# A change to a kernel

A Trainium2 kernel in raw Bass. Each change is traced through the code before it is run; then its result is given, and at the end why.

## The inputs

From the reference program:

~~~python
kernel_name = 'mk_conv_preact_d2_conv_nchw32_r4_a6f6dc'
_drawn_inputs = setup_inputs
def setup_inputs(seed: int=0):
    np.random.seed(seed)
    _w = jnp.asarray
    def _rec_inputs():
        import jax
        import jax.numpy as jnp
        _gk = jax.random.key(seed)
        x = -0.0003482 + 1 * jax.random.normal(jax.random.fold_in(_gk, 1), (16, 32, 48, 48), jnp.float32)
        return x
    x = _rec_inputs()
    def _L0_conv_setup():
        import jax, jax.numpy as jnp
        import numpy as np
        K = 9
        PAD = 4
        N_OUT, C_IN = (32, 32)
        def _gaussian_kernels(weight, k):
            sx, sy = (weight[..., 0], weight[..., 1])
            rad = weight[..., 2] / 180.0 * jnp.pi
            c, s = (jnp.cos(rad), jnp.sin(rad))
            sx2, sy2 = (sx * sx, sy * sy)
            a = c * c * sx2 + s * s * sy2
            b = c * s * (sx2 - sy2)
            d = s * s * sx2 + c * c * sy2
            det = a * d - b * b
            ia, ib, id_ = (d / det, -b / det, a / det)
            ax = jnp.arange(k, dtype=jnp.float32) - k // 2
            xx = ax[None, :]
            yy = ax[:, None]
            q = ia[..., None, None] * (xx * xx) + 2.0 * ib[..., None, None] * (xx * yy) + id_[..., None, None] * (yy * yy)
            ker = jnp.exp(-0.5 * q)
            return ker / jnp.sum(ker, axis=(-2, -1), keepdims=True)
        key = jax.random.key(seed)
        k1, k2, k3, k4, k5 = jax.random.split(key, 5)
        x = jax.random.normal(k1, (16, C_IN, 48, 48), jnp.float32)
        sx = jax.random.uniform(k2, (N_OUT, C_IN), jnp.float32, 0.2, 4.0)
        sy = jax.random.uniform(k3, (N_OUT, C_IN), jnp.float32, 0.2, 4.0)
        th = jax.random.uniform(k4, (N_OUT, C_IN), jnp.float32, 0.0, 2.0 * np.pi)
        weight = jnp.stack([sx, sy, th], axis=-1)
        bias = jax.random.normal(k5, (N_OUT,), jnp.float32) * 0.01
        return {'x': x, 'weight': weight, 'bias': bias}
    _L0_conv_all = _L0_conv_setup()
    _L0_conv_in = {k: v for k, v in _L0_conv_all.items() if k in ('weight', 'bias')}
    del _L0_conv_all
    def _L1_conv_setup():
        import jax, jax.numpy as jnp
        import numpy as np
        key = jax.random.key(seed)
        k1, k2 = jax.random.split(key)
        x = jax.random.normal(k1, (8, 32, 63, 63), dtype=jnp.float32)
        weight = jax.random.normal(k2, (32, 32, 5, 5), dtype=jnp.float32)
        return {'x': x, 'weight': weight}
    _L1_conv_all = _L1_conv_setup()
    _L1_conv_in = {k: v for k, v in _L1_conv_all.items() if k in ('weight',)}
    del _L1_conv_all
    return {'x': x, 'L0_conv_weight': _L0_conv_in['weight'], 'L0_conv_bias': _L0_conv_in['bias'], 'L1_conv_weight': _L1_conv_in['weight']}
def setup_inputs(seed=0):
    import zlib
    import numpy as np
    out = dict(_drawn_inputs(seed))
    spreads = {}
    factors = {'L0_conv_bias': 8.0}
    for name, (base, spread) in spreads.items():
        noise = np.random.default_rng([zlib.crc32(name.encode()), seed]).standard_normal(out[name].shape)
        drawn = base * np.exp(spread * noise) if base else spread * noise
        out[name] = jnp.asarray(drawn.astype(out[name].dtype))
    for name, factor in factors.items():
        out[name] = (out[name] * factor).astype(out[name].dtype)
    return out
~~~

## The kernel

This version passes the check below. Parts that the changes do not touch are left out, as marked.

~~~python
from contextlib import ExitStack
import numpy as np
import concourse.bass as bass
from concourse import mybir
ALU = mybir.AluOpType
ACT = mybir.ActivationFunctionType
AX_X, AX_XY = mybir.AxisListType.X, mybir.AxisListType.XY
F32 = mybir.dt.float32
F16 = mybir.dt.float16
BF16 = mybir.dt.bfloat16
I32 = mybir.dt.int32
RMAX = bass.bass_isa.ReduceOp.max
P = 128
B, C, H, W = 16, 32, 48, 48
RB = P // C
T = H // RB
IMG = 2
NP = B // IMG
PAIR = T * IMG * W
GROUPS = 16
N_GROUP = (C // GROUPS) * H * W
U = W // 3
OUTN = T * IMG * U
STREAMS = (1, 2, 0, 3, 4)
K1, K2 = 9, 5
PAD1 = 4
G1, G2 = 3, 2
GROUP_ORDER = (1, 0, 2)
KB1, KB2 = 3, 2
U1, U2 = U + G1 - 1, U + G2 - 1
W1 = 3 * (U1 - 1) + 5
W2 = W + 4
R1, R2 = T * IMG, (T + 1) * IMG
X_SCALE = 64.0
W_SCALE = 4096.0
OUT_FACTORS = (-1 / 2, 1 / 6, -1 / 6, 1 / 2, 1 / 6, 1 / 3, 2 / 3, 1.0)
EPS = 1e-5
ROUND = 12582912.0
TWO_PI = 6.2831850
NF = len(OUT_FACTORS)
NE = KB1 * RB
SPOS = {j: i + 1 for i, j in enumerate((3, 1, 2, 0, 4))}
PRESUM = (1, 2, 0, 4)
W2SRC = (5, 6, 0, 11, 0)
W2COUNT = (2, 4, 6, 8, 9)
SMALL = 10
WARMING = 13
XDMA, ZDMA = RB, 6
def table_constants():
    kr = np.arange(P)[:, None] // C
    e = np.arange(NE)[None, :]
    yy = (RB * (e // RB) - e % RB + kr - PAD1).astype(np.float32)
    mask = np.where(np.abs(yy) <= PAD1, 0.0, -1e30).astype(np.float32)
    grp = (np.arange(P) % C) // (C // GROUPS)
    gm = (grp[:, None] == grp[None, :]).astype(np.float32) / np.float32(N_GROUP)
    fac = np.tile(np.array(OUT_FACTORS) / (X_SCALE * W_SCALE), (P, 1))
    return np.concatenate([yy, yy * yy, mask, gm, fac], axis=1).astype(np.float32)
def build(nc, x, w0, bias, w1, tables, out):
    with ExitStack() as ctx:
        def sb(name, shape, dt=F32):
            return ctx.enter_context(nc.sbuf_tensor(name, shape, dt))
        def sem(name):
            return ctx.enter_context(nc.semaphore(name))
        X = sb("X", [P, NP * PAIR])
        P1 = sb("P1", [P, R1, W1])
        Z = sb("Z", [P, R2, W])
        P2 = sb("P2", [P, R2, W2])
        pre = {1: sb("pre1", [P, 4, R1 * U1]), 2: sb("pre2", [P, 4, R2 * U2])}
        s32 = {1: sb("s32_1", [P, 5, R1 * U1]), 2: sb("s32_2", [P, 5, R2 * U2])}
        hi = {1: sb("hi1", [P, 5, R1, U1], F16), 2: sb("hi2", [P, 5, R2, U2], F16)}
        lo = {1: sb("lo1", [P, 5, R1, U1], F16), 2: sb("lo2", [P, 5, R2, U2], F16)}
        wh = {1: sb("wh1", [P, 5, G1 * KB1 * P], F16), 2: sb("wh2", [P, 5, G2 * KB2 * P], F16)}
        wl = {1: sb("wl1", [P, 5, G1 * KB1 * P], F16), 2: sb("wl2", [P, 5, G2 * KB2 * P], F16)}
        m1b = {1: sb("m1b1", [P, OUTN]), 2: sb("m1b2", [P, OUTN])}
        psum_ = {1: sb("ps1", [P, OUTN]), 2: sb("ps2", [P, OUTN])}
        pdif = {1: sb("pd1", [P, OUTN]), 2: sb("pd2", [P, OUTN])}
        bias_c = {1: sb("bias1", [P, 1]), 2: sb("bias2", [P, 1])}
        warm = sb("warm", [P, 1])
        junk = sb("junk", [P, 2, T * W], BF16)
        sums = {1: sb("sums1", [P, 4]), 2: sb("sums2", [P, 4])}
        mom = {1: sb("mom1", [P, 2, IMG]), 2: sb("mom2", [P, 2, IMG])}
        msq = {1: sb("msq1", [P, IMG]), 2: sb("msq2", [P, IMG])}
# ... lines 83 to 91 left out
        factor_t = tab[:, 3 * NE + P:]
        osc = {1: factor_t, 2: sb("osc2", [P, NF])}
        prm = sb("prm", [P, C, 3])
        turn = sb("turn", [P, 2, C])
# ... lines 96 to 103 left out
        ca = pre[2][:, :, 0:NE * C]
        def ca_rows(k):
            return ca[:, k - 1, :].rearrange("p (e o) -> p e o", o=C)
        ak = sb("ak", [P, 4, C])
        arg = sb("arg", [P, K1, NE * C])
        ker = arg
        gt = sb("gt", [P, 5, G1 * NE * C])
        ksg = sb("ksg", [P, G1, C])
        ksum = sb("ksum", [P, C])
        krec = sb("krec", [P, C])
        rs = sb("rs", [P, C])
        NW2 = KB2 * RB
        stage = sb("stage", [P, C, NW2 * K2])
        g2t = sb("g2t", [P, 8, NW2, C])
        wmax = sb("wmax", [P, 1])
        wall = sb("wall", [P, 1])
        wclamp = sb("wclamp", [P, 1])
        wpow = sb("wpow", [P, 1], I32)
        winv = sb("winv", [P, 1], I32)
        wsc = sb("wsc", [P, 1])
        banks = ctx.enter_context(nc.psum_tensor("banks", [P, 8, 512], F32))
        BANK = {1: (0, 1, 2, 3, 4), 2: (5, 6, 0, 1, 2)}
        BANK_LAST = (5, 6, 0, 3, 4)
        STAT = {1: banks[:, 7, 0:4], 2: banks[:, 7, 4:8]}
        x_loaded = sem("x_loaded")
        tab_loaded = sem("tab_loaded")
        prm_loaded = sem("prm_loaded")
        bias_loaded = sem("bias_loaded")
        stage_loaded = sem("stage_loaded")
        z_loaded = sem("z_loaded")
        stored = sem("stored")
        pads_zero = sem("pads_zero")
        stage_zero = sem("stage_zero")
        consts_set = sem("consts_set")
        sums_done = {1: sem("sums1_done"), 2: sem("sums2_done")}
        plain_sums = sem("plain_sums")
        stat_mm = {1: sem("stat1_mm"), 2: sem("stat2_mm")}
        small = {1: sem("small1"), 2: sem("small2")}
        std_done = {1: sem("std1_done"), 2: sem("std2_done")}
        norm_done = {1: sem("norm1_done"), 2: sem("norm2_done")}
        pre_done = {1: sem("pre1_done"), 2: sem("pre2_done")}
        s_done = {1: sem("s1_done"), 2: sem("s2_done")}
        hi_done = {1: sem("hi1_done"), 2: sem("hi2_done")}
        lo_done = {1: sem("lo1_done"), 2: sem("lo2_done")}
        conv_mm = {1: sem("conv1_mm"), 2: sem("conv2_mm")}
        m1_read = {1: sem("m1_read1"), 2: sem("m1_read2")}
        mid_done = {1: sem("mid1_done"), 2: sem("mid2_done")}
        res_done = {1: sem("res1_done"), 2: sem("res2_done")}
        out_done = {1: sem("out1_done"), 2: sem("out2_done")}
        dve_w = sem("dve_w")
        pool_w = sem("pool_w")
# ... lines 155 to 163 left out
        wmax_done = sem("wmax_done")
        def pair(n):
            return X[:, bass.ds(n * PAIR, PAIR)]
        def image(n, i):
            return pair(n).rearrange("p (t m x) -> p t m x", t=T, m=IMG)[:, :, i, :]
        def cols(n, v):
            return pair(n).rearrange("p (r u v) -> p (r u) v", u=U, v=3)[:, :, v]
        USED = {1: {0: (1, U1), 1: (1, U1 - 1), 2: (1, U1 - 1), 3: (0, U1), 4: (0, U1 - 1)},
                2: {0: (0, U2), 1: (0, U2), 2: (0, U2), 3: (0, U2), 4: (0, U2 - 1)}}
        NU = {1: U1, 2: U2}
        def dcol(c, k, j):
            lo_, hi_ = USED[c][j]
            return (P1 if c == 1 else P2)[:, :, 3 * lo_ + k:3 * (hi_ - 1) + k + 1:3]
        def tiles(buf, c, i, j):
            lo_, hi_ = USED[c][j]
            return buf[c][:, i, :].rearrange("p (r u) -> p r u", u=NU[c])[:, :, lo_:hi_]
        def half(buf, c, j):
            lo_, hi_ = USED[c][j]
            if j == 3 and c == 1:
                lo_, hi_ = 1, U1 - 1
            return buf[c][:, j, :, lo_:hi_]
        def full(c, j):
            if j == 3 and c == 1:
                return tiles(s32, 1, 3, 1)
            return tiles(s32, c, j, j)
        def tap2(k):
            return stage[:, :, :].rearrange("p o (e j) -> p e o j", j=K2)[:, :, :, K2 - 1 - k]
        def W2PARTS(j):
            return {0: ((0, tap2(0)), (1, tap2(3))),
                    1: ((0, g2t[:, 1, :, :]), (1, g2t[:, 2, :, :])),
                    2: ((0, g2t[:, 3, :, :]), (1, g2t[:, 4, :, :])),
                    3: ((0, g2t[:, 7, :, :]), (1, g2t[:, 6, :, :])),
                    4: ((0, tap2(2)),)}[j]
        def tap(k):
            return ker[:, :, :].rearrange("p (g k) e -> p g k e", k=3)[:, :, k, :]
        def per_row(v):
            return v.unsqueeze(2).to_broadcast([P, NE, C])
        def per_chan(v):
            return v.unsqueeze(1).to_broadcast([P, NE, C])
        centre = arg[:, PAD1, :].rearrange("p (e o) -> p e o", o=C)
        def gtv(i):
            return gt[:, i, :].rearrange("p (g e) -> p g e", g=G1)
        def per_output(v, rows):
            return v[:, :].unsqueeze(1).to_broadcast([P, rows, C])
        PADDED2 = ((1, 1 + W, 1, 0, W, 1), (0, W2, W2 - 1, 1, 3, 1), (W + 1, W + 3, 1, W - 2, W - 4, -1))
        block = ctx.enter_context(nc.Block())
        def wait(eng, s, v):
            if isinstance(v, int) and v <= 0:
                return
            eng.wait_ge(s, v)
        MARK = {}
        def pre_sum(nce, eng, c, n, i):
            j = PRESUM[i]
            a, b, op = ((1, 2, ALU.add), (1, 2, ALU.subtract), (0, 2, ALU.subtract), (4, 2, ALU.subtract))[i]
            if i == 0:
                eng.wait_ge(norm_done[c], IMG * (n + 1))
                wait(eng, s_done[c], 5 * n)
            nce.tensor_tensor(tiles(pre, c, i, j), dcol(c, a, j), dcol(c, b, j), op).then_inc(pre_done[c], 1)
        def addressed(eng):
            eng.nop(nofuse=True)
            eng.wait_ge(consts_set, 1)
        @block.sync
        def _(sp):
            def rows(dram, n):
                return dram[bass.ds(n * IMG, IMG)].rearrange("m c (t k) x -> k c t m x", k=RB)
            def load(n):
                for k in range(RB):
                    dst = pair(n)[k * C:(k + 1) * C].rearrange("p (t m x) -> p t m x", t=T, m=IMG)
                    sp.dma_start(dst, rows(x, n)[k]).then_inc(x_loaded, 16)
            def store(n):
                sp.wait_ge(out_done[2], 5 * n + 5)
                for i in range(IMG):
                    dst = out[bass.ds(n * IMG + i, 1)].rearrange("m c (t k) x -> (m k) c t x", k=RB)
                    sp.dma_start(dst, image(n, i)).then_inc(stored, 16)
            def shift(n):
                RW = IMG * W
                zf = Z[:, :, :].rearrange("p r x -> p (r x)")
                src = pair(n)
                sp.wait_ge(out_done[1], 5 * n + 5)
                wait(sp, norm_done[2], n)
                sp.dma_start(zf[C:P, 0:PAIR], src[0:P - C, :]).then_inc(z_loaded, 16)
                sp.dma_start(zf[0:C, RW:RW + PAIR], src[P - C:P, :]).then_inc(z_loaded, 16)
                ends = ((0, 0, 1), (1, T, H - 2), (2, T, H - 3), (3, T, 2))
                for k, t, r in ends:
                    kr, tr = r % RB, r // RB
                    sp.dma_start(zf[k * C:(k + 1) * C, t * RW:(t + 1) * RW],
                                 src[kr * C:(kr + 1) * C, tr * RW:(tr + 1) * RW]).then_inc(z_loaded, 16)
            PER = XDMA * 16
            for k in range(2):
                sp.dma_start(prm[k * C:(k + 1) * C], w0.rearrange("o c j -> c o j")).then_inc(prm_loaded, 16)
            load(0)
            sp.wait_ge(stage_zero, 1)
            for k in range(RB):
                sp.dma_start(stage[k * C:(k + 1) * C, :, k * K2:k * K2 + K2 * K2],
                             w1.rearrange("o c i j -> c o (i j)")).then_inc(stage_loaded, 16)
            for k in range(RB):
                sp.dma_start(bias_c[1][k * C:(k + 1) * C, :], bias.rearrange("(o i) -> o i", i=1)).then_inc(bias_loaded, 16)
            sp.wait_ge(x_loaded, PER)
            load(1)
            sp.wait_ge(x_loaded, 2 * PER)
            load(2)
            def step(n, prefetch, last=False):
                if prefetch:
                    sp.wait_ge(x_loaded, PER * (n + 3))
                    load(n + 3)
                if not last:
                    shift(n)
                if not (isinstance(n, int) and n == 0):
                    store(n - 1)
            step(0, True)
            step(1, True)
            with sp.Fori(2, NP - 3) as n:
                step(n, True)
            step(NP - 3, False)
            step(NP - 2, False)
            step(NP - 1, False)
            step(NP, False, last=True)
            sp.wait_ge(stored, 16 * IMG * NP)
        @block.vector
        def _(dve):
            count = [0]
            def done(ins):
                count[0] += 1
                ins.then_inc(dve_w, 1)
            def stage_end():
                dve.wait_ge(dve_w, count[0])
            tt, ts, stt = nc.vector.tensor_tensor, nc.vector.tensor_scalar, nc.vector.scalar_tensor_tensor
            def angles():
                dve.wait_ge(prm_loaded, 16 * RB)
                done(ts(turn[:, 0, :], prm[:, :, 2], 1.0 / 360.0, None, ALU.mult))
                done(ts(turn[:, 1, :], prm[:, :, 2], 1.0 / 360.0, 0.25, ALU.mult, ALU.add))
                stage_end()
                done(ts(rnd[:, :, :], turn[:, :, :], ROUND, None, ALU.add))
                stage_end()
                done(ts(rnd2[:, :, :], rnd[:, :, :], -ROUND, None, ALU.add))
                stage_end()
                done(tt(frac[:, :, :], turn[:, :, :], rnd2[:, :, :], ALU.subtract))
                MARK["angle"] = count[0]
            def covariance():
                mul = ALU.mult
                done(tt(wq[:, 0, :], prm[:, :, 0], prm[:, :, 0], mul))
                done(tt(wq[:, 1, :], prm[:, :, 1], prm[:, :, 1], mul))
                dve.wait_ge(sin_done, 1)
                done(tt(scq[:, :, :], sc[:, :, :], sc[:, :, :], mul))
                done(tt(q[:, 0, :], sc[:, 0, :], sc[:, 1, :], mul))
                stage_end()
                done(tt(q[:, 1, :], scq[:, 1, :], wq[:, 0, :], mul))
                done(tt(q[:, 2, :], scq[:, 0, :], wq[:, 1, :], mul))
                done(tt(q[:, 3, :], scq[:, 0, :], wq[:, 0, :], mul))
                done(tt(q[:, 4, :], scq[:, 1, :], wq[:, 1, :], mul))
                done(tt(q[:, 5, :], wq[:, 0, :], wq[:, 1, :], ALU.subtract))
                stage_end()
                done(tt(q[:, 6, :], q[:, 1, :], q[:, 2, :], ALU.add))
                done(tt(q[:, 7, :], q[:, 3, :], q[:, 4, :], ALU.add))
                done(tt(q[:, 8, :], q[:, 0, :], q[:, 5, :], mul))
                stage_end()
                done(tt(q[:, 9, :], q[:, 6, :], q[:, 7, :], mul))
                done(tt(q[:, 10, :], q[:, 8, :], q[:, 8, :], mul))
                stage_end()
                done(tt(q[:, 11, :], q[:, 9, :], q[:, 10, :], ALU.subtract))
                stage_end()
                done(nc.vector.reciprocal(q[:, 12, :], q[:, 11, :]))
                stage_end()
                done(stt(q[:, 13, :], q[:, 7, :], -0.5, q[:, 12, :], mul, mul))
                done(tt(q[:, 14, :], q[:, 8, :], q[:, 12, :], mul))
                done(stt(q[:, 15, :], q[:, 6, :], -0.5, q[:, 12, :], mul, mul))
                stage_end()
                MARK["quadratic"] = count[0]
            def exponents():
                mul = ALU.mult
                dve.wait_ge(tab_loaded, 16)
                done(tt(centre, per_row(yy2_t), per_chan(q[:, 15, :]), mul))
                for k in range(1, 5):
                    done(ts(ak[:, k - 1, :], q[:, 13, :], float(k * k), None, mul))
                stage_end()
                done(tt(centre, centre, per_row(mask_t), ALU.add))
                stage_end()
                MARK["centre"] = count[0]
                for k in range(1, 4):
                    done(tt(ca_rows(k), centre, per_chan(ak[:, k - 1, :]), ALU.add))
                stage_end()
                dve.wait_ge(exponents_pool, 2)
                btf = bt[:, :, :].rearrange("p e o -> p (e o)")
                taps = iter(range(K1))
                def next_exponent():
                    t = next(taps, None)
                    if t == PAD1:
                        t = next(taps)
                    if t is not None:
                        k = t - PAD1
                        done(stt(arg[:, t, :], btf, float(k), ca[:, abs(k) - 1, :], mul, ALU.add))
                        if t % 3 == 2:
                            MARK["exponents", t // 3] = count[0]
                small_stats(1, 0, fill=next_exponent)
                for _ in range(K1):
                    next_exponent()
            def kernel_group(g):
                dve.wait_ge(even_done, g + 1)
                done(tt(gtv(1)[:, g], gtv(0)[:, g], tap(1)[:, g], ALU.add))
                stage_end()
                done(nc.vector.tensor_reduce(ksg[:, g, :], gtv(1)[:, g].rearrange("p (r o) -> p o r", o=C), AX_X, ALU.add))
                stage_end()
                if g > 0:
                    done(tt(ksum[:, :], ksg[:, 0, :] if g == 1 else ksum[:, :], ksg[:, g, :], ALU.add))
            def kernel_scale():
                stage_end()
                done(nc.vector.reciprocal(krec[:, :], ksum[:, :]))
                stage_end()
            def scaled(j, g, src):
                dst = gtv(j)[:, g].rearrange("p (r o) -> p r o", o=C)
                done(stt(dst, src[:, g].rearrange("p (r o) -> p r o", o=C), W_SCALE, per_output(krec, NE), ALU.mult, ALU.mult))
                MARK["scaled", j, g] = count[0]
            def scale_stream1():
                for g in GROUP_ORDER:
                    scaled(1, g, gtv(1))
                done(ts(rs[:, :], krec[:, :], W_SCALE, None, ALU.mult))
            def kernel_stream2():
                for g in GROUP_ORDER:
                    done(tt(gtv(2)[:, g], tap(1)[:, g], gtv(0)[:, g], ALU.subtract))
                for i, g in enumerate(GROUP_ORDER):
                    if i == 0:
                        stage_end()
                    scaled(2, g, gtv(2))
            def kernel_stream0():
                for g in GROUP_ORDER:
                    scaled(0, g, tap(0))
            def kernel_stream3():
                done(stt(gtv(4), tap(1), 2.0, tap(0), ALU.mult, ALU.add))
                stage_end()
                done(stt(gtv(3), tap(2), 4.0, gtv(4), ALU.mult, ALU.add))
                stage_end()
                MARK["free", 4] = count[0]
                for g in GROUP_ORDER:
                    scaled(3, g, gtv(3))
            def layer2_largest():
                dve.wait_ge(stage_loaded, 16 * RB)
                done(nc.vector.tensor_reduce(wmax[:, :], stage[:, :, :].rearrange("p o e -> p (o e)"), AX_X, ALU.max,
                                             apply_absolute_value=True))
                MARK["largest2"] = count[0]
# ... lines 403 to 414 left out
            def low_layer2():
                m = 0
                for k in range(5):
                    j = STREAMS[k]
                    dve.wait_ge(pool_w, W2SRC[k])
                    for g, src in W2PARTS(j):
                        m += 1
                        dve.wait_ge(wh2_done, m)
                        sl = slice(g * NW2 * C, (g + 1) * NW2 * C)
                        stt(wl[2][:, j, sl].rearrange("p (e o) -> p e o", o=C), src, wsc[:, 0:1],
                            wh[2][:, j, sl].rearrange("p (e o) -> p e o", o=C), ALU.mult, ALU.subtract).then_inc(wl2_done, 1)
            def small_stats(c, n, fill=lambda: None):
                dve.wait_ge(stat_mm[c], n + 1)
                wait(dve, norm_done[c], IMG * n)
                nc.vector.tensor_copy(mom[c][:, :, :].rearrange("p a b -> p (a b)"), STAT[c]).then_inc(small[c], 1)
                mean, ex2 = mom[c][:, 0, :], mom[c][:, 1, :]
                at = SMALL * n
                fill()
                dve.wait_ge(small[c], at + 1)
                stt(msq[c][:, :], mean, -1.0, mean, ALU.mult, ALU.mult).then_inc(small[c], 1)
                fill()
                dve.wait_ge(small[c], at + 2)
# ... lines 437 to 445 left out
                dve.wait_ge(small[c], at + 5)
                stt(msq[c][:, :], vare[c][:, :], 1.0 / (X_SCALE * X_SCALE), rcp[c][:, :], ALU.mult, ALU.mult).then_inc(small[c], 1)
                fill()
                dve.wait_ge(small[c], at + 6)
# ... lines 450 to 457 left out
                dve.wait_ge(small[c], at + 9)
                stt(gof[c][:, :], mean, -1.0, gsc[c][:, :], ALU.mult, ALU.mult).then_inc(small[c], 1)
            def last_plain_sums():
                dve.wait_ge(out_done[1], 5 * NP)
                dve.wait_ge(stat_mm[2], NP - 1)
                for i in range(IMG):
                    nc.vector.tensor_reduce(sums[2][:, i:i + 1], image(NP - 1, i), AX_XY, ALU.add).then_inc(plain_sums, 1)
            def last_normalise():
                n, i = NP - 1, IMG - 1
                dve.wait_ge(small[2], SMALL * NP)
                dve.wait_ge(z_loaded, ZDMA * 16 * NP)
                dve.wait_ge(pre_done[2], 4 * n)
                src = Z[:, :, :].rearrange("p (t m) x -> p t m x", m=IMG)[:, :, i, :]
                dst = P2[:, :, :].rearrange("p (t m) x -> p t m x", m=IMG)[:, :, i, :]
                for d0, d1, ds_, s0, s1, ss in PADDED2:
                    ins = ts(dst[:, :, d0:d1:ds_], src[:, :, s0:s1:ss], gsc[2][:, i:i + 1], gof[2][:, i:i + 1],
                             ALU.mult, ALU.add)
                ins.then_inc(norm_done[2], 1)
            def stream3(c, n):
                dve.wait_ge(norm_done[c], IMG * (n + 1))
                wait(dve, lo_done[c], 5 * n)
                tt(tiles(s32, c, 3, 3), dcol(c, 3, 3), dcol(c, 1, 3), ALU.subtract).then_inc(s_done[c], 1)
            def make_stream(c, n, i):
                j = PRESUM[i]
                dve.wait_ge(pre_done[c], 4 * n + i + 1)
                if i == 0:
                    dve.wait_ge(s_done[c], 5 * n + 1)
                a, t_, dst = tiles(s32, c, 3, j), tiles(pre, c, i, j), tiles(s32, c, j, j)
                if j == 1:
                    tt(dst, a, t_, ALU.subtract).then_inc(s_done[c], 1)
                elif j == 2:
                    stt(dst, t_, 3.0, a, ALU.mult, ALU.add).then_inc(s_done[c], 1)
                elif j == 0:
                    stt(dst, t_, 2.0, a, ALU.mult, ALU.add).then_inc(s_done[c], 1)
                else:
                    stt(dst, a, -2.0, t_, ALU.mult, ALU.add).then_inc(s_done[c], 1)
            def low_half(c, n, k):
                j = STREAMS[k]
                dve.wait_ge(hi_done[c], 5 * n + k + 1)
                tt(half(lo, c, j), full(c, j), half(hi, c, j), ALU.subtract).then_inc(lo_done[c], 1)
            def own_stream(c, n, i):
                pre_sum(nc.vector, dve, c, n, i)
                make_stream(c, n, i)
            def product(c, k, last=False):
                return banks[:, BANK_LAST[k] if last else BANK[c][k], 0:OUTN]
            def middle(c, n):
                dve.wait_ge(conv_mm[c], 5 * n + 2)
                dve.wait_ge(m1_read[c], n + 1)
                wait(dve, res_done[c], 3 * n)
                stt(psum_[c][:, :], product(c, 1), osc[c][:, 1:2], m1b[c][:, :], ALU.mult, ALU.add).then_inc(mid_done[c], 1)
                stt(pdif[c][:, :], product(c, 1), osc[c][:, 2:3], m1b[c][:, :], ALU.mult, ALU.add).then_inc(mid_done[c], 1)
            def add_m0(c, n):
                dve.wait_ge(conv_mm[c], 5 * n + 3)
                dve.wait_ge(res_done[c], 3 * n + 1)
                stt(cols(n, 0), product(c, 2), osc[c][:, 3:4], cols(n, 0), ALU.mult, ALU.add).then_inc(out_done[c], 1)
            def add_m3(c, n, last=False):
                dve.wait_ge(conv_mm[c], 5 * n + 4)
                dve.wait_ge(res_done[c], 3 * n + 3)
                stt(cols(n, 1), product(c, 3, last), osc[c][:, 5:6], cols(n, 1), ALU.mult, ALU.add).then_inc(out_done[c], 1)
                stt(cols(n, 2), product(c, 3, last), osc[c][:, 6:7], cols(n, 2), ALU.mult, ALU.add).then_inc(out_done[c], 1)
                dve.wait_ge(out_done[c], 5 * n + 1)
                stt(cols(n, 0), product(c, 3, last), osc[c][:, 4:5], cols(n, 0), ALU.mult, ALU.add).then_inc(out_done[c], 1)
            def add_m4(c, n, last=False):
                dve.wait_ge(conv_mm[c], 5 * n + 5)
                dve.wait_ge(out_done[c], 5 * n + 3)
                stt(cols(n, 2), product(c, 4, last), osc[c][:, 7:8], cols(n, 2), ALU.mult, ALU.add).then_inc(out_done[c], 1)
            angles()
            covariance()
            exponents()
            kernel_group(0)
            stream3(1, 0)
            own_stream(1, 0, 0)
            kernel_group(1)
            kernel_group(2)
            kernel_scale()
            scale_stream1()
            low_half(1, 0, 0)
            make_stream(1, 0, 1)
            kernel_stream2()
            low_half(1, 0, 1)
            kernel_stream0()
            make_stream(1, 0, 2)
            low_half(1, 0, 2)
            kernel_stream3()
            make_stream(1, 0, 3)
            low_half(1, 0, 3)
            low_half(1, 0, 4)
            middle(1, 0)
            small_stats(1, 1)
            layer2_largest()
            dve.wait_ge(consts_set, 1)
            def streams_ahead(c, n):
                stream3(c, n)
                make_stream(c, n, 0)
                make_stream(c, n, 1)
                low_half(c, n, 0)
                make_stream(c, n, 2)
                low_half(c, n, 1)
                make_stream(c, n, 3)
            def streams_alone(c, n):
                stream3(c, n)
                own_stream(c, n, 0)
                own_stream(c, n, 1)
                low_half(c, n, 0)
                own_stream(c, n, 2)
                low_half(c, n, 1)
                own_stream(c, n, 3)
            def layer1_streams(n):
                stream3(1, n)
                for i in range(4):
                    make_stream(1, n, i)
            def low_halves(c, n, ks):
                for k in ks:
                    low_half(c, n, k)
            def first_step():
                stream3(1, 1)
                for i in range(4):
                    own_stream(1, 1, i)
                low_half(1, 1, 0)
                layer2_scale()
                add_m0(1, 0)
                add_m3(1, 0)
                add_m4(1, 0)
                low_half(1, 1, 1)
                small_stats(1, 2)
                low_halves(1, 1, range(2, 5))
                small_stats(2, 0)
                middle(1, 1)
                low_layer2()
            def second_step():
                add_m0(1, 1)
                streams_ahead(2, 0)
                add_m3(1, 1)
                low_half(2, 0, 2)
                small_stats(1, 3)
                add_m4(1, 1)
                low_halves(2, 0, range(3, 5))
                middle(2, 0)
                stream3(1, 2)
                make_stream(1, 2, 0)
                make_stream(1, 2, 1)
                add_m0(2, 0)
                low_half(1, 2, 0)
                make_stream(1, 2, 2)
                make_stream(1, 2, 3)
                low_half(1, 2, 1)
                small_stats(2, 1)
                add_m3(2, 0)
                low_halves(1, 2, range(2, 5))
                add_m4(2, 0)
            def step(n, ahead=True):
                streams_ahead(2, n - 1)
                low_halves(2, n - 1, range(2, 5))
                middle(1, n)
                add_m0(1, n)
                if ahead:
                    small_stats(1, n + 2)
                add_m3(1, n)
                add_m4(1, n)
                layer1_streams(n + 1)
                middle(2, n - 1)
                low_halves(1, n + 1, range(5))
                add_m0(2, n - 1)
                small_stats(2, n)
                add_m3(2, n - 1)
                add_m4(2, n - 1)
            def last_steps():
                n = NP - 1
                streams_ahead(2, n - 1)
                low_halves(2, n - 1, range(2, 5))
                middle(1, n)
                add_m0(1, n)
                add_m3(1, n)
                add_m4(1, n)
                last_plain_sums()
                small_stats(2, n)
                last_normalise()
                middle(2, n - 1)
                streams_alone(2, n)
                add_m0(2, n - 1)
                low_half(2, n, 2)
                add_m3(2, n - 1)
                low_half(2, n, 3)
                middle(2, n)
                low_half(2, n, 4)
                add_m4(2, n - 1)
                add_m0(2, n)
                add_m3(2, n, last=True)
                add_m4(2, n, last=True)
            first_step()
            second_step()
            with dve.Fori(2, NP - 2) as n:
                step(n)
            step(NP - 2, ahead=False)
            last_steps()
        @block.scalar
        def _(act):
            for k in range(2, RB):
                act.dma_start(prm[k * C:(k + 1) * C], w0.rearrange("o c j -> c o j")).then_inc(prm_loaded, 16)
            act.dma_start(tab[:, :], tables).then_inc(tab_loaded, 16)
            def channel_sums(c, n, shared=False):
                if c == 1:
                    act.wait_ge(x_loaded, 16 * XDMA * (n + 1))
                else:
                    act.wait_ge(out_done[1], 5 * n + 5)
                wait(act, stat_mm[c], n)
                waste = junk[:, c - 1, :].rearrange("p (t x) -> p t x", t=T)
                first_i = IMG if shared else 0
                for i in range(first_i, 2 * IMG):
                    wait(act, sums_done[c], 2 * IMG * n + i - first_i)
                    addressed(act)
                    nc.scalar.activation(waste, image(n, i % IMG), (ACT.Identity, ACT.Square)[i // IMG],
                                         accum_out=sums[c][:, i:i + 1]).then_inc(sums_done[c], 1)
            def standard_deviation(c, n):
                act.wait_ge(small[c], SMALL * n + 4)
                nc.scalar.activation(std[c][:, :], vare[c][:, :], ACT.Sqrt,
                                     scale=1.0 / (X_SCALE * X_SCALE)).then_inc(std_done[c], 1)
            def normalise1(n):
                act.wait_ge(small[1], SMALL * (n + 1))
                wait(act, s_done[1], 5 * n)
                wait(act, pre_done[1], 4 * n)
                act.wait_ge(pads_zero, 1)
                addressed(act)
                for i in range(IMG):
                    dst = P1[:, :, :].rearrange("p (t m) x -> p t m x", m=IMG)[:, :, i, PAD1:PAD1 + W]
                    nc.scalar.activation(dst, image(n, i), ACT.Identity, bias=gof[1][:, i:i + 1],
                                         scale=gsc[1][:, i:i + 1]).then_inc(norm_done[1], 1)
            def normalise2(n, shared=False):
                act.wait_ge(small[2], SMALL * (n + 1))
                act.wait_ge(z_loaded, ZDMA * 16 * (n + 1))
                wait(act, s_done[2], 5 * n)
                wait(act, pre_done[2], 4 * n)
                for i in range(IMG - 1 if shared else IMG):
                    src = Z[:, :, :].rearrange("p (t m) x -> p t m x", m=IMG)[:, :, i, :]
                    dst = P2[:, :, :].rearrange("p (t m) x -> p t m x", m=IMG)[:, :, i, :]
                    for d0, d1, ds_, s0, s1, ss in PADDED2:
                        ins = nc.scalar.activation(dst[:, :, d0:d1:ds_], src[:, :, s0:s1:ss], ACT.Identity,
                                                   bias=gof[2][:, i:i + 1], scale=gsc[2][:, i:i + 1])
                    ins.then_inc(norm_done[2], 1)
            def high_half(c, n, k):
                j = STREAMS[k]
                act.wait_ge(s_done[c], 5 * n + SPOS[j])
                wait(act, conv_mm[c], 5 * n + k + 1 - 5)
                nc.scalar.copy(half(hi, c, j), full(c, j)).then_inc(hi_done[c], 1)
            def read_m1(c, n):
                act.wait_ge(conv_mm[c], 5 * n + 1)
                wait(act, mid_done[c], 2 * n)
                nc.scalar.activation(m1b[c][:, :], banks[:, BANK[c][0], 0:OUTN], ACT.Identity,
                                     bias=bias_c[c][:, 0:1], scale=osc[c][:, 0:1]).then_inc(m1_read[c], 1)
            def high_kernel(k):
                j = STREAMS[k]
# ... lines 709 to 744 left out
            high_half(1, 0, 4)
            act.wait_ge(bias_loaded, 16 * RB)
            read_m1(1, 0)
            standard_deviation(1, 1)
            high_kernel(4)
            def high_halves(c, n, ks):
                for k in ks:
                    high_half(c, n, k)
            def first_step():
                normalise1(1)
                channel_sums(1, 2)
                high_halves(1, 1, range(5))
                high_layer2()
                standard_deviation(1, 2)
                channel_sums(2, 0)
                standard_deviation(2, 0)
                read_m1(1, 1)
            def second_step():
                normalise2(0)
                normalise1(2)
                channel_sums(1, 3)
                high_halves(2, 0, range(5))
                standard_deviation(1, 3)
                read_m1(2, 0)
                channel_sums(2, 1)
                high_halves(1, 2, range(5))
                standard_deviation(2, 1)
            def step(n, ahead=True):
                normalise2(n - 1)
                normalise1(n + 1)
                high_halves(2, n - 1, range(2))
                read_m1(1, n)
                high_halves(2, n - 1, range(2, 5))
                if ahead:
                    channel_sums(1, n + 2)
                    standard_deviation(1, n + 2)
                channel_sums(2, n)
                read_m1(2, n - 1)
                high_halves(1, n + 1, range(5))
                standard_deviation(2, n)
# ... lines 785 to 803 left out
        def _(pool):
# ... lines 805 to 809 left out
            def done(ins):
                count[0] += 1
                ins.then_inc(pool_w, 1)
            def stage_end():
                pool.wait_ge(pool_w, count[0])
            def exponent_terms():
                pool.wait_ge(tab_loaded, 16)
                pool.wait_ge(dve_w, MARK["quadratic"])
                tt(bt[:, :, :], per_row(yy_t), per_chan(q[:, 14, :]), ALU.mult).then_inc(exponents_pool, 1)
                pool.wait_ge(dve_w, MARK["centre"])
                tt(ca_rows(4), centre, per_chan(ak[:, 3, :]), ALU.add).then_inc(exponents_pool, 1)
            def even_taps(g):
                pool.wait_ge(exp_done, g + 1)
                tt(gtv(0)[:, g], tap(0)[:, g], tap(2)[:, g], ALU.add).then_inc(even_done, 1)
            def layer2_taps12():
                pool.wait_ge(stage_loaded, 16 * RB)
                done(tt(g2t[:, 0, :, :], tap2(0), tap2(2), ALU.add))
                done(tt(g2t[:, 2, :, :], tap2(3), tap2(4), ALU.add))
# ... lines 828 to 832 left out
            def layer2_taps3a():
                stage_end()
                done(tt(g2t[:, 5, :, :], g2t[:, 7, :, :], tap2(0), ALU.add))
# ... lines 836 to 844 left out
            def pre_sums(c, n):
                for i in range(4):
                    pre_sum(nc.gpsimd, pool, c, n, i)
            def scale_stream4():
                pool.wait_ge(dve_w, MARK["free", 4])
                for g in range(G1):
                    src = tap(2)[:, g, :].rearrange("p (e o) -> p e o", o=C)
                    ins = tt(gtv(4)[:, g, :].rearrange("p (e o) -> p e o", o=C), src, per_output(rs, NE), ALU.mult)
                ins.then_inc(stream4_scaled, 1)
# ... lines 854 to 865 left out
            def residual(c, n):
                for i, (v, src) in enumerate(((0, psum_), (1, pdif), (2, psum_))):
                    if i == 0:
# ... lines 869 to 871 left out
                        else:
                            pool.wait_ge(z_loaded, ZDMA * 16 * (n + 1))
                            shared = isinstance(n, int) and n == NP - 1
                            pool.wait_ge(sums_done[2], 2 * IMG * (n + 1) - (IMG if shared else 0))
                            if shared:
                                pool.wait_ge(plain_sums, IMG)
                    if i == 1:
                        pool.wait_ge(mid_done[c], 2 * n + 2)
                    addressed(pool)
                    tt(cols(n, v), cols(n, v), src[c][:, :], ALU.add).then_inc(res_done[c], 1)
            exponent_terms()
            layer2_taps12()
# ... lines 884 to 898 left out
            nc.gpsimd.partition_all_reduce(wall[:, :], wmax[:, :], P, RMAX).then_inc(wmax_done, 1)
            def step(n, prep, first=False, last=False):
                early = isinstance(n, int) and n < 2
                if early:
                    residual(1, n)
                if first:
                    layer2_taps3b()
                if not first and not last:
                    pre_sums(2, n - 1)
                if not last and not early:
                    residual(1, n)
                if prep and not first:
                    pre_sums(1, n + 1)
                if not first:
                    residual(2, n - 1)
# ... lines 914 to 920 left out
        def _(pe):
            KB = {1: KB1, 2: KB2}
            G = {1: G1, 2: G2}
            def stats(c, n, shared=False):
                pe.wait_ge(sums_done[c], 2 * IMG * (n + 1) - (IMG if shared else 0))
                if shared:
                    pe.wait_ge(plain_sums, IMG)
                nc.tensor.matmul(STAT[c], group_t, sums[c][:, :], start=True, stop=True).then_inc(stat_mm[c], 1)
            def spans(c, j, g, b):
                if c == 2:
# ... lines 931 to 935 left out
                return rows_out, rows_in, (u0, u1)
            def conv_stream(c, n, k, first=False, final=False):
                j = STREAMS[k]
                groups = 1 if (c == 2 and j == 4) else G[c]
# ... lines 940 to 944 left out
                for part, (wbuf, xbuf) in enumerate(parts):
# ... lines 946 to 951 left out
                    for i, (g, b) in enumerate(steps):
# ... lines 953 to 957 left out
                        ins = nc.tensor.matmul(dst[:, o0:o1, u0:u1], wbuf[c][:, j, at:at + P],
                                               xbuf[c][:, j, i0:i1, g + u0:g + u1],
                                               start=(part == 0 and i == 0),
                                               stop=(part == 2 and i == len(steps) - 1))
                ins.then_inc(conv_mm[c], 1)
            def bank_free(c, n, k, final=False):
                if c == 1:
                    if k < 3:
                        wait(pe, out_done[2], 5 * (n - 2) + (1, 4, 5)[k])
                        if isinstance(n, int) and n == 1:
                            pe.wait_ge(*((m1_read[1], 1), (mid_done[1], 2), (out_done[1], 1))[k])
                    else:
                        wait(pe, out_done[1], 5 * (n - 1) + (4, 5)[k - 3])
                elif k == 0:
                    wait(pe, m1_read[2], n)
                elif k == 1:
                    wait(pe, mid_done[2], 2 * n)
                elif final and k == 2:
                    pe.wait_ge(out_done[2], 5 * (n - 1) + 1)
                elif final:
                    pe.wait_ge(out_done[1], 5 * n + k + 1)
                elif k == 2:
                    pe.wait_ge(m1_read[1], n + 2)
                elif k == 3:
                    pe.wait_ge(mid_done[1], 2 * (n + 2))
                else:
                    pe.wait_ge(out_done[1], 5 * (n + 1) + 1)
            def step(n, prep, ahead, first=False, last=False):
                early = isinstance(n, int) and n < 2
                if not last:
                    for k in range(5):
                        bank_free(1, n, k)
                        conv_stream(1, n, k, first)
                        if k == 2 and first:
                            stats(1, 1)
                        if k == 1 and isinstance(n, int) and n == 1:
                            stats(2, 0)
                        if k == (4 if early else 3) and ahead:
                            stats(1, n + 2)
                if not first:
                    for k in range(5):
                        if isinstance(n, int) and n == 1:
                            parts = W2COUNT[k]
                            pe.wait_ge(wh2_done, parts)
                            pe.wait_ge(wl2_done, parts)
                        bank_free(2, n - 1, k, final=last)
                        conv_stream(2, n - 1, k, final=last)
                        if not last and k == (4 if early else 2 if prep else 0):
                            stats(2, n, shared=not prep)
# ... lines 1007 to 1018 left out
def kernel(x, L0_conv_weight, L0_conv_bias, L1_conv_weight):
# ... lines 1020 to 1029 left out
    args = [nc.dram_tensor(f"in_{k}", a.shape, mybir.dt.from_np(a.dtype), kind="ExternalInput").ap()
            for k, a in arrays.items()]
    out = nc.dram_tensor("out", (B, C, H, W), F32, kind="ExternalOutput").ap()
# ... lines 1033 to 1036 left out
~~~

## The check

Each version is built for the chip and then run in the instruction-level simulator with its race detector on. The run must end, and the outputs must be finite and agree with the reference within bounds. A version can fail by a data race, a semaphore race, a deadlock, NaN or inf, wrong values, a read of memory that it has not written, or a refusal by the build. The simulator fills memory that was never written with NaN and refuses most reads of bytes that still belong to an earlier tile.

## Change 1, to the kernel above

~~~diff
--- before.py
+++ after.py
@@ -45,7 +45,7 @@
 W2COUNT = (2, 4, 6, 8, 9)
 SMALL = 10
 WARMING = 13
-XDMA, ZDMA = RB, 6
+XDMA, ZDMA = IMG, 6
 def table_constants():
     kr = np.arange(P)[:, None] // C
     e = np.arange(NE)[None, :]
@@ -224,17 +224,18 @@
             eng.wait_ge(consts_set, 1)
         @block.sync
         def _(sp):
-            def rows(dram, n):
-                return dram[bass.ds(n * IMG, IMG)].rearrange("m c (t k) x -> k c t m x", k=RB)
+            def dram_image(dram, n, i):
+                return dram[bass.ds(n * IMG + i, 1)].rearrange("m c (t k) x -> (m k) c t x", k=RB)
             def load(n):
-                for k in range(RB):
-                    dst = pair(n)[k * C:(k + 1) * C].rearrange("p (t m x) -> p t m x", t=T, m=IMG)
-                    sp.dma_start(dst, rows(x, n)[k]).then_inc(x_loaded, 16)
-            def store(n):
-                sp.wait_ge(out_done[2], 5 * n + 5)
                 for i in range(IMG):
-                    dst = out[bass.ds(n * IMG + i, 1)].rearrange("m c (t k) x -> (m k) c t x", k=RB)
-                    sp.dma_start(dst, image(n, i)).then_inc(stored, 16)
+                    sp.dma_start(image(n, i), dram_image(x, n, i)).then_inc(x_loaded, 16)
+            def store(n, last=False):
+                for i in range(IMG):
+                    if last:
+                        sp.wait_ge(out_done[2], 5 * n + 1 + 4 * (i + 1))
+                    elif i == 0:
+                        sp.wait_ge(out_done[2], 5 * n + 5)
+                    sp.dma_start(dram_image(out, n, i), image(n, i)).then_inc(stored, 16)
             def shift(n):
                 RW = IMG * W
                 zf = Z[:, :, :].rearrange("p r x -> p (r x)")
@@ -269,7 +270,7 @@
                 if not last:
                     shift(n)
                 if not (isinstance(n, int) and n == 0):
-                    store(n - 1)
+                    store(n - 1, last)
             step(0, True)
             step(1, True)
             with sp.Fori(2, NP - 3) as n:
@@ -498,8 +499,8 @@
             def own_stream(c, n, i):
                 pre_sum(nc.vector, dve, c, n, i)
                 make_stream(c, n, i)
-            def product(c, k, last=False):
-                return banks[:, BANK_LAST[k] if last else BANK[c][k], 0:OUTN]
+            def product(c, k):
+                return banks[:, BANK[c][k], 0:OUTN]
             def middle(c, n):
                 dve.wait_ge(conv_mm[c], 5 * n + 2)
                 dve.wait_ge(m1_read[c], n + 1)
@@ -510,17 +511,31 @@
                 dve.wait_ge(conv_mm[c], 5 * n + 3)
                 dve.wait_ge(res_done[c], 3 * n + 1)
                 stt(cols(n, 0), product(c, 2), osc[c][:, 3:4], cols(n, 0), ALU.mult, ALU.add).then_inc(out_done[c], 1)
-            def add_m3(c, n, last=False):
+            def add_m3(c, n):
                 dve.wait_ge(conv_mm[c], 5 * n + 4)
                 dve.wait_ge(res_done[c], 3 * n + 3)
-                stt(cols(n, 1), product(c, 3, last), osc[c][:, 5:6], cols(n, 1), ALU.mult, ALU.add).then_inc(out_done[c], 1)
-                stt(cols(n, 2), product(c, 3, last), osc[c][:, 6:7], cols(n, 2), ALU.mult, ALU.add).then_inc(out_done[c], 1)
+                stt(cols(n, 1), product(c, 3), osc[c][:, 5:6], cols(n, 1), ALU.mult, ALU.add).then_inc(out_done[c], 1)
+                stt(cols(n, 2), product(c, 3), osc[c][:, 6:7], cols(n, 2), ALU.mult, ALU.add).then_inc(out_done[c], 1)
                 dve.wait_ge(out_done[c], 5 * n + 1)
-                stt(cols(n, 0), product(c, 3, last), osc[c][:, 4:5], cols(n, 0), ALU.mult, ALU.add).then_inc(out_done[c], 1)
-            def add_m4(c, n, last=False):
+                stt(cols(n, 0), product(c, 3), osc[c][:, 4:5], cols(n, 0), ALU.mult, ALU.add).then_inc(out_done[c], 1)
+            def last_output():
+                n, f = NP - 1, osc[2]
+                m3, m4 = (banks[:, BANK_LAST[k], 0:OUTN].rearrange("p (t m u) -> p t m u", m=IMG, u=U) for k in (3, 4))
+                dve.wait_ge(conv_mm[2], 5 * n + 4)
+                dve.wait_ge(res_done[2], 3 * NP)
+                for i in range(IMG):
+                    y = [image(n, i)[:, :, v::3] for v in range(3)]
+                    for v, col in ((2, 6), (1, 5), (0, 4)):
+                        if v == 0:
+                            dve.wait_ge(out_done[2], 5 * n + 1)
+                        stt(y[v], m3[:, :, i, :], f[:, col:col + 1], y[v], ALU.mult, ALU.add).then_inc(out_done[2], 1)
+                    dve.wait_ge(conv_mm[2], 5 * NP)
+                    dve.wait_ge(out_done[2], 5 * n + 1 + 4 * i + 1)
+                    stt(y[2], m4[:, :, i, :], f[:, 7:8], y[2], ALU.mult, ALU.add).then_inc(out_done[2], 1)
+            def add_m4(c, n):
                 dve.wait_ge(conv_mm[c], 5 * n + 5)
                 dve.wait_ge(out_done[c], 5 * n + 3)
-                stt(cols(n, 2), product(c, 4, last), osc[c][:, 7:8], cols(n, 2), ALU.mult, ALU.add).then_inc(out_done[c], 1)
+                stt(cols(n, 2), product(c, 4), osc[c][:, 7:8], cols(n, 2), ALU.mult, ALU.add).then_inc(out_done[c], 1)
             angles()
             covariance()
             exponents()
@@ -642,8 +657,7 @@
                 low_half(2, n, 4)
                 add_m4(2, n - 1)
                 add_m0(2, n)
-                add_m3(2, n, last=True)
-                add_m4(2, n, last=True)
+                last_output()
             first_step()
             second_step()
             with dve.Fori(2, NP - 2) as n:
@@ -656,18 +670,24 @@
                 act.dma_start(prm[k * C:(k + 1) * C], w0.rearrange("o c j -> c o j")).then_inc(prm_loaded, 16)
             act.dma_start(tab[:, :], tables).then_inc(tab_loaded, 16)
             def channel_sums(c, n, shared=False):
-                if c == 1:
+                if c == 1 and not (isinstance(n, int) and n == 0):
                     act.wait_ge(x_loaded, 16 * XDMA * (n + 1))
-                else:
+                elif c == 2:
                     act.wait_ge(out_done[1], 5 * n + 5)
                 wait(act, stat_mm[c], n)
                 waste = junk[:, c - 1, :].rearrange("p (t x) -> p t x", t=T)
-                first_i = IMG if shared else 0
-                for i in range(first_i, 2 * IMG):
-                    wait(act, sums_done[c], 2 * IMG * n + i - first_i)
-                    addressed(act)
-                    nc.scalar.activation(waste, image(n, i % IMG), (ACT.Identity, ACT.Square)[i // IMG],
-                                         accum_out=sums[c][:, i:i + 1]).then_inc(sums_done[c], 1)
+                kinds = ((1, ACT.Square),) if shared else ((0, ACT.Identity), (1, ACT.Square))
+                count = 0
+                for i in range(IMG):
+                    if c == 1 and isinstance(n, int) and n == 0:
+                        act.wait_ge(x_loaded, 16 * (i + 1))
+                    for kind, function in kinds:
+                        wait(act, sums_done[c], 2 * IMG * n + count)
+                        addressed(act)
+                        col = IMG * kind + i
+                        nc.scalar.activation(waste, image(n, i), function,
+                                             accum_out=sums[c][:, col:col + 1]).then_inc(sums_done[c], 1)
+                        count += 1
             def standard_deviation(c, n):
                 act.wait_ge(small[c], SMALL * n + 4)
                 nc.scalar.activation(std[c][:, :], vare[c][:, :], ACT.Sqrt,
~~~

### Trace

1. Hunks in order.
   - `XDMA` goes from RB = 4 to IMG = 2. It scales every `x_loaded` target.
   - `load` issues one 128-partition DMA per image into `image(n, i)`. `store` gains `last`, with `out_done[2]` waits of 5n+1+4(i+1). The SP `step` passes `last`.
   - `product`, `add_m3` and `add_m4` lose `last`. `last_output` is new: per image it reads banks 3 and 4 (`BANK_LAST`), writes X and increments `out_done[2]`.
   - `last_steps` calls `last_output()` after `add_m0(2, n)`.
   - `channel_sums` loops image by image, and for c = 1, n = 0 it waits on `x_loaded` per image. It touches `junk`, `sums` and `sums_done`.

2. Load shapes. `dram[bass.ds(n * IMG + i, 1)].rearrange("m c (t k) x -> (m k) c t x", k=RB)` is [4, 32, 12, 48]. `image(n, i)` is [128, 12, 48], and 4·32 = 128. Row 4t+k of channel c goes to partition 32k+c, position t. The removed load put `rows(x, n)[k]` at `[k * C:(k + 1) * C]`, the same placement. The SBUF side steps partitions in dim 0 only, and the last dim is contiguous with 48 floats. Each image covers half of the pair, and the two halves are disjoint. Layout closes.

3. Load counts. Each `load` adds 2·16 = 32. PER = 32. SP issues `load(0)`, waits 32, issues `load(1)`, waits 64, issues `load(2)`. In `step(n, True)` it waits 32(n+3) before `load(n + 3)`: 96 for n = 0, 128 for n = 1. The last prefetch is in the loop's last trip, n = 4, loading pair 7 after 224. For n ≥ 1 ACT waits 32(n+1), a full group boundary: pair 1 at 64, pair 2 at 96. `load(n+1)` cannot be issued until group n is complete, so nothing from a later group can fill those counts. These waits close.

4. The new inner wait. For c = 1, n = 0, ACT runs `act.wait_ge(x_loaded, 16 * (i + 1))`: 16 for image 0, 32 for image 1. Question: does 16 mean that image 0 has landed? SP issues
   `sp.dma_start(image(n, i), dram_image(x, n, i)).then_inc(x_loaded, 16)`
   twice in `load(0)`, with no `sp.wait_ge` between i = 0 and i = 1. Both DMAs are in flight on one semaphore. The Trainium skill, on DMA bandwidth and descriptors, says that a DMA's 16 increments come from engines that finish independently, and that with two DMAs in flight sharing a semaphore, a wait for the first one's total can pass before it has landed because the second's early completions fill the count. Each copy has an outermost size of 128 on the SBUF side, but on DRAM the slowest non-1 dim is 4 (or what the builder makes of it). If k = 4, the sequencer posts the other 12 increments at once for each DMA: 12 + 12 = 24 is past 16 with no data landed. If k = 16, 8 engines done with both images also give 16. Either way, increments of image 1's DMA can meet the wait meant for image 0.

5. Does another wait protect that read? Before image 0's Identity pass stand `wait(act, sums_done[1], 0)`, which returns without a wait, `wait(act, stat_mm[1], 0)`, likewise, and `addressed(act)`, which waits `consts_set` ≥ 1. `consts_set` is not fed by the load DMAs in any printed line; its incrementing lines are left out, and the same wait existed beside an explicit `x_loaded` wait. SP's queue order gives no help, as issue order is not completion order. The former wait was 16·4 = 64, the whole group. The fault from step 4 stands: a partial threshold on a shared semaphore. The data consequence is an activation reading `image(0, 0)` before its DMA has finished.

6. Image 1 of pair 0 waits 32, the whole group. `load(1)` is issued only after SP also sees 32, so that wait is sound.

7. `sums_done` order. Unshared, counts run 0..3: image 0 Identity to col 0, Square to col 2, image 1 Identity to col 1, Square to col 3. `mom` is [P, 2, IMG], so cols 0,1 stay means and 2,3 squares. Each activation waits 4n+count, which orders the `junk` rewrites. Shared: only Square, cols 2 and 3, waits 28 and 29 for n = 7. `stats(..., shared)` waits 4·8 − 2 = 30. The plain sums fill cols 0 and 1 from DVE. Consistent.

8. `last_output` with n = 7. `add_m0(2, 7)` brings `out_done[2]` to 36 = 5n+1. Image 0: y[2] → 37, y[1] → 38, wait 36, y[0] → 39, wait `conv_mm[2]` ≥ 40, wait 37, y[2] with m4 → 40. Image 1: 41, 42, then y[0] → 43 behind wait 36, then wait 36+4+1 = 41, and m4 → 44. The wait of 41 covers image 1's own y[2] write, as all increments come from DVE in order. y[0] needs `add_m0`, which is value 36. Every read-after-write has its wait.

9. Shapes there. OUTN = 12·2·16 = 384, viewed as (t m u), gives [128, 12, 16] per image. `image(n, i)[:, :, v::3]` is [128, 12, 16]. Column factors 6, 5, 4 and 7 match the removed calls. The banks are 3 and 4. `conv_mm[2]` ≥ 39 comes before bank 3 is read and ≥ 40 before bank 4, so PE has left both. Each `stt` has one PSUM tensor input.

10. Last store. `store(7, True)` waits 40 for image 0 and 44 for image 1. At 40, y[2] with m4 of image 0 is written and its y[1], y[0] came earlier; image 1 writes disjoint bytes. The `stored` total stays 16·2·8 = 256. The printed `bank_free` waits on `out_done[2]` never exceed 5(n−1)+1 for the final step. No hang.

11. Left-out parts, among them the ACT prologue that calls `channel_sums(1, 0)` and parts of `residual` and `last_steps`, are not guessed at; `stats(1, …)` and `normalise1` for pair 0 need those sums, so the n = 0 branch is evidently exercised.

12. Forecast. The tail rework, the stores and the counts hold. The one fault is at the very start: `x_loaded` ≥ 16 with two unordered 16-increment DMAs in flight, a wait that different increments can meet. A race detector should name the semaphore first; a data race on `image(0, 0)` is its second form.

Verdict before the run: it fails with a semaphore race (chance of passing: 6 in 100).

### Result

The version failed with a semaphore race.

~~~text
SemaphoreRace: Activation (I-1181) waits for semaphore $100 x_loaded >= 16, which can be met by SP (I-54) (incremented it to 16) and also by SP (I-55) (incremented it to 32): on hardware the wait may pass after either.
~~~

## Trying a fix

Step 4 found this fault: I-54 and I-55 are likely the two DMAs of `load(0)`, both in flight on `x_loaded` $100, and ACT's wait for 16 takes either. The second must be issued after the first has landed; pacing them in `load` preserves every later count.

~~~diff
--- before.py
+++ after.py
@@ -229,4 +229,6 @@
             def load(n):
                 for i in range(IMG):
+                    if isinstance(n, int) and n == 0 and i > 0:
+                        sp.wait_ge(x_loaded, 16 * i)
                     sp.dma_start(image(n, i), dram_image(x, n, i)).then_inc(x_loaded, 16)
             def store(n, last=False):
~~~

Until SP sees 16, only image 0's DMA can raise `x_loaded`, so 16 means that image 0 has landed; image 1's increments come after those that ACT counts. Image 0's DMA waits on nothing, so no deadlock arises. Group totals stay 32 per pair, so other waits keep their targets. The price is that the two first loads no longer overlap. A second fault hidden in the reworked tail is the remaining risk. Chance of passing: 88 in 100.

The patched version passed the check.

The pass confirms that ordering image 1's first load behind image 0's removes the race; the patched version was not run on a chip. "The second must be issued after the first has landed" is too strong: a semaphore per image would also do. That keeps the overlap of the two loads; this patch adds more order than needed and also puts SP's `stage` and `bias_c` loads behind the landing of image 0. The passes over single images stay.

## Why change 1 failed

The deciding rule comes from the Trainium skill's page on DMA bandwidth and descriptors: on a semaphore shared by two DMAs in flight, a partial total does not say which one landed. The former kernel was protected because ACT waited for 64, the full total of its four DMAs.

A chip would be exposed too: ACT could sum stale bytes of `image(0, 0)` (not run).

The trace in hindsight. The forecast was right. Steps 4 and 5 decided it: step 4 found the partial threshold, and step 5 found no printed wait protecting that read, since both `wait` calls have value 0.

Recounted: 224 before `load(7)`, 28 and 29 for the shared sums, 30 for `stats`, and 36 to 44 in `last_output`. Step 1 is too broad where it says that `XDMA` scales every `x_loaded` target: the new wait `16 * (i + 1)` does not use it, and step 4 reads that wait correctly.

Step 4's k = 4 was a conditional guess about the access pattern; its k = 16 case suffices. Steps 5 and 11 rest on left-out lines (what feeds `consts_set`, the ACT prologue). The result settles that the n = 0 branch is built, since Activation waits for 16. The patched version leaves `last_output`, `store` and the reordered sums as change 1 wrote them, so its pass supports steps 7 to 10 in that whole, though none of those parts was tested alone.

To carry over. When one full-group DMA wait is split into per-transfer waits, check whether the transfers are in flight together on one semaphore; if they are, a partial total identifies no transfer, so each needs its own semaphore or has to be issued after the one before it has landed.
